# Retiming the miscellaneous PSUM fills of both attention layers, and moving three layer-0 weight loads into the norm phase

A Trainium2 kernel in raw Bass, reviewed for correctness before it was run.

## The reference

~~~python
import numpy as np
import jax
import jax.numpy as jnp
def _softmax(x, axis=-1):
    return jax.nn.softmax(x, axis=axis)
def _gelu(x):
    return jax.nn.gelu(x, approximate=True)
def _silu(x):
    return jax.nn.silu(x)
def _sigmoid(x):
    return jax.nn.sigmoid(x)
def _layernorm(x, axis=-1, eps=1e-05):
    m = jnp.mean(x, axis=axis, keepdims=True)
    v = jnp.var(x, axis=axis, keepdims=True)
    return (x - m) / jnp.sqrt(v + eps)
def _scatter_add(tgt, idx, src, axis=0):
    return tgt.at[idx].add(src)
def _segment_sum(src, seg, n):
    return jax.ops.segment_sum(src, seg, n)
kernel_name = 'mk_sandwich_d2_jaxref_r8_ec12b3'
def setup_inputs(seed: int=0):
    np.random.seed(seed)
    _w = jnp.asarray
    def _L0_attn_setup():
        import jax, jax.numpy as jnp
        import numpy as np
        HIDDEN = 256
        KEY_DIM = 256
        NUM_HEADS = 16
        HEAD_DIM = KEY_DIM // NUM_HEADS
        ROPE_THETA = 10000.0
        EPS = 1e-05
        def rms_norm(x, w, eps=EPS):
            var = jnp.mean(x * x, axis=-1, keepdims=True)
            return x * jax.lax.rsqrt(var + eps) * w
        def apply_rope(x, theta_base=ROPE_THETA):
            b, s, h, d = x.shape
            half = d // 2
            freqs = theta_base ** (jnp.arange(half, dtype=x.dtype) * (-2.0 / d))
            freqs = jnp.concatenate([freqs, freqs], axis=-1)
            pos = jnp.arange(s, dtype=x.dtype)
            ang = pos[:, None] * freqs[None, :]
            cos = jnp.cos(ang)[None, :, None, :]
            sin = jnp.sin(ang)[None, :, None, :]
            x_even = x[..., 0::2]
            x_odd = x[..., 1::2]
            x1 = jnp.concatenate([x_even, x_even], axis=-1)
            x2 = jnp.concatenate([x_odd, x_odd], axis=-1)
            even_mask = (jnp.arange(d) % 2 == 0)[None, None, None, :]
            return jnp.where(even_mask, cos * x1 - sin * x2, sin * x1 + cos * x2)
        key = jax.random.key(seed)
        ks = jax.random.split(key, 10)
        B, S = (2, 256)
        s_in = 1.0 / np.sqrt(HIDDEN)
        s_k = 1.0 / np.sqrt(KEY_DIM)
        return {'x': jax.random.normal(ks[0], (B, S, HIDDEN), dtype=jnp.float32), 'rms_w': jnp.ones((HIDDEN,), dtype=jnp.float32), 'wq': jax.random.normal(ks[1], (HIDDEN, KEY_DIM), dtype=jnp.float32) * s_in, 'bq': jnp.zeros((KEY_DIM,), dtype=jnp.float32), 'wk': jax.random.normal(ks[2], (HIDDEN, KEY_DIM), dtype=jnp.float32) * s_in, 'bk': jnp.zeros((KEY_DIM,), dtype=jnp.float32), 'wv': jax.random.normal(ks[3], (HIDDEN, KEY_DIM), dtype=jnp.float32) * s_in, 'bv': jnp.zeros((KEY_DIM,), dtype=jnp.float32), 'wo': jax.random.normal(ks[4], (KEY_DIM, HIDDEN), dtype=jnp.float32) * s_k, 'bo': jnp.zeros((HIDDEN,), dtype=jnp.float32)}
    _L0_attn_in = _L0_attn_setup()
    def _L0_ffn_setup():
        import jax, jax.numpy as jnp
        import numpy as np
        import math
        D_MODEL = 256
        D_FF = 1024
        NUM_EXPERTS = 8
        TOP_K = 2
        CAPACITY_FACTOR = 1.25
        BATCH, SEQ = (4, 256)
        def _moe_forward(x, Wg, w1, w2):
            B, T, d = x.shape
            S = B * T
            E, K = (NUM_EXPERTS, TOP_K)
            C = math.ceil(CAPACITY_FACTOR * S * K / E)
            xr = x.reshape(S, d)
            probs = jax.nn.softmax(xr @ Wg, axis=-1)
            gate_vals, expert_idx = jax.lax.top_k(probs, K)
            flat_e = expert_idx.reshape(-1)
            oh = jax.nn.one_hot(flat_e, E, dtype=jnp.int32)
            pos = jnp.sum((jnp.cumsum(oh, axis=0) - 1) * oh, axis=1)
            kept = pos < C
            i = jnp.arange(S * K)
            slot = i % K * S + i // K
            sentinel = S * K
            pos_w = jnp.where(kept, pos, C)
            dispatch_mask = jnp.full((E, C), sentinel, dtype=jnp.int32)
            dispatch_mask = dispatch_mask.at[flat_e, pos_w].set(slot.astype(jnp.int32), mode='drop')
            combine_weights = (gate_vals * kept.reshape(S, K)).T
            dispatched = xr[dispatch_mask.reshape(-1) % S].reshape(E, C, d)
            h = jax.nn.relu(jnp.einsum('ecd,edf->ecf', dispatched, w1))
            expert_out = jnp.einsum('ecf,efd->ecd', h, w2)
            rerouted = jnp.zeros((S * K + 1, d), dtype=expert_out.dtype)
            rerouted = rerouted.at[dispatch_mask.reshape(-1)].set(expert_out.reshape(-1, d))
            rerouted = rerouted[:-1].reshape(K, S, d)
            out = jnp.einsum('ks,ksm->sm', combine_weights, rerouted)
            return out.reshape(B, T, d)
        key = jax.random.key(seed)
        k1, k2, k3, k4 = jax.random.split(key, 4)
        x = jax.random.normal(k1, (BATCH, SEQ, D_MODEL), dtype=jnp.float32)
        Wg = jax.random.normal(k2, (D_MODEL, NUM_EXPERTS), dtype=jnp.float32) * 0.02
        w1 = jax.random.normal(k3, (NUM_EXPERTS, D_MODEL, D_FF), dtype=jnp.float32) * 0.02
        w2 = jax.random.normal(k4, (NUM_EXPERTS, D_FF, D_MODEL), dtype=jnp.float32) * 0.02
        return {'x': x, 'Wg': Wg, 'w1': w1, 'w2': w2}
    _L0_ffn_in = _L0_ffn_setup()
    def _L1_attn_setup():
        import jax, jax.numpy as jnp
        import numpy as np
        B, S, D, H = (2, 256, 256, 16)
        HD = D // H
        SCALE = 1.0 / np.sqrt(D).astype(np.float32)
        key = jax.random.key(seed)
        k1, k2, k3 = jax.random.split(key, 3)
        x = jax.random.normal(k1, (B, S, D), dtype=jnp.float32)
        W_qkv = jax.random.normal(k2, (3 * D, D), dtype=jnp.float32) * (1.0 / np.sqrt(D))
        W_proj = jax.random.normal(k3, (D, D), dtype=jnp.float32) * (1.0 / np.sqrt(D))
        return {'x': x, 'W_qkv': W_qkv, 'W_proj': W_proj}
    _L1_attn_in = _L1_attn_setup()
    def _L1_ffn_setup():
        import jax, jax.numpy as jnp
        import numpy as np
        N_EXPERTS = 8
        TOP_K = 2
        C = 256
        H = 128
        HS = 256
        B, T = (1, 64)
        SCALE = 0.02
        key = jax.random.key(seed)
        ks = jax.random.split(key, 10)
        x = jax.random.normal(ks[0], (B, T, C), dtype=jnp.float32)
        gate_w = jax.random.normal(ks[1], (N_EXPERTS, C), dtype=jnp.float32) * SCALE
        w_gate = jax.random.normal(ks[2], (N_EXPERTS, H, C), dtype=jnp.float32) * SCALE
        w_up = jax.random.normal(ks[3], (N_EXPERTS, H, C), dtype=jnp.float32) * SCALE
        w_down = jax.random.normal(ks[4], (N_EXPERTS, C, H), dtype=jnp.float32) * SCALE
        sh_gate = jax.random.normal(ks[5], (HS, C), dtype=jnp.float32) * SCALE
        sh_up = jax.random.normal(ks[6], (HS, C), dtype=jnp.float32) * SCALE
        sh_down = jax.random.normal(ks[7], (C, HS), dtype=jnp.float32) * SCALE
        se_gate_w = jax.random.normal(ks[8], (1, C), dtype=jnp.float32) * SCALE
        return {'x': x, 'gate_w': gate_w, 'w_gate': w_gate, 'w_up': w_up, 'w_down': w_down, 'sh_gate': sh_gate, 'sh_up': sh_up, 'sh_down': sh_down, 'se_gate_w': se_gate_w}
    _L1_ffn_in = _L1_ffn_setup()
    _d = {'L0_attn_x': _L0_attn_in['x'], 'L0_attn_rms_w': _L0_attn_in['rms_w'], 'L0_attn_wq': _L0_attn_in['wq'], 'L0_attn_bq': _L0_attn_in['bq'], 'L0_attn_wk': _L0_attn_in['wk'], 'L0_attn_bk': _L0_attn_in['bk'], 'L0_attn_wv': _L0_attn_in['wv'], 'L0_attn_bv': _L0_attn_in['bv'], 'L0_attn_wo': _L0_attn_in['wo'], 'L0_attn_bo': _L0_attn_in['bo'], 'L0_ffn_Wg': _L0_ffn_in['Wg'], 'L0_ffn_w1': _L0_ffn_in['w1'], 'L0_ffn_w2': _L0_ffn_in['w2'], 'L1_attn_W_qkv': _L1_attn_in['W_qkv'], 'L1_attn_W_proj': _L1_attn_in['W_proj'], 'L1_ffn_gate_w': _L1_ffn_in['gate_w'], 'L1_ffn_w_gate': _L1_ffn_in['w_gate'], 'L1_ffn_w_up': _L1_ffn_in['w_up'], 'L1_ffn_w_down': _L1_ffn_in['w_down'], 'L1_ffn_sh_gate': _L1_ffn_in['sh_gate'], 'L1_ffn_sh_up': _L1_ffn_in['sh_up'], 'L1_ffn_sh_down': _L1_ffn_in['sh_down'], 'L1_ffn_se_gate_w': _L1_ffn_in['se_gate_w']}
    _x0 = _d['L0_attn_x']
    _d['L0_attn_x'] = jax.random.normal(jax.random.fold_in(jax.random.key(seed), 1), (4, 512, 256), dtype=_x0.dtype)
    del _x0
    return _d
def reference(L0_attn_x, L0_attn_rms_w, L0_attn_wq, L0_attn_bq, L0_attn_wk, L0_attn_bk, L0_attn_wv, L0_attn_bv, L0_attn_wo, L0_attn_bo, L0_ffn_Wg, L0_ffn_w1, L0_ffn_w2, L1_attn_W_qkv, L1_attn_W_proj, L1_ffn_gate_w, L1_ffn_w_gate, L1_ffn_w_up, L1_ffn_w_down, L1_ffn_sh_gate, L1_ffn_sh_up, L1_ffn_sh_down, L1_ffn_se_gate_w):
    def _L0_attn_ref(x, rms_w, wq, bq, wk, bk, wv, bv, wo, bo):
        import jax, jax.numpy as jnp
        import numpy as np
        HIDDEN = 256
        KEY_DIM = 256
        NUM_HEADS = 16
        HEAD_DIM = KEY_DIM // NUM_HEADS
        ROPE_THETA = 10000.0
        EPS = 1e-05
        def rms_norm(x, w, eps=EPS):
            var = jnp.mean(x * x, axis=-1, keepdims=True)
            return x * jax.lax.rsqrt(var + eps) * w
        def apply_rope(x, theta_base=ROPE_THETA):
            b, s, h, d = x.shape
            half = d // 2
            freqs = theta_base ** (jnp.arange(half, dtype=x.dtype) * (-2.0 / d))
            freqs = jnp.concatenate([freqs, freqs], axis=-1)
            pos = jnp.arange(s, dtype=x.dtype)
            ang = pos[:, None] * freqs[None, :]
            cos = jnp.cos(ang)[None, :, None, :]
            sin = jnp.sin(ang)[None, :, None, :]
            x_even = x[..., 0::2]
            x_odd = x[..., 1::2]
            x1 = jnp.concatenate([x_even, x_even], axis=-1)
            x2 = jnp.concatenate([x_odd, x_odd], axis=-1)
            even_mask = (jnp.arange(d) % 2 == 0)[None, None, None, :]
            return jnp.where(even_mask, cos * x1 - sin * x2, sin * x1 + cos * x2)
        B, S, _ = x.shape
        residual = x
        xn = rms_norm(x, rms_w)
        q = (xn @ wq + bq).reshape(B, S, NUM_HEADS, HEAD_DIM)
        k = (xn @ wk + bk).reshape(B, S, NUM_HEADS, HEAD_DIM)
        v = (xn @ wv + bv).reshape(B, S, NUM_HEADS, HEAD_DIM)
        q = apply_rope(q)
        k = apply_rope(k)
        scores = jnp.einsum('bshd,bthd->bhst', q, k) / jnp.sqrt(jnp.asarray(HEAD_DIM, dtype=x.dtype))
        causal = jnp.tril(jnp.ones((S, S), dtype=bool))[None, None]
        scores = jnp.where(causal, scores, -jnp.inf)
        probs = jax.nn.softmax(scores, axis=-1)
        out = jnp.einsum('bhst,bthd->bshd', probs, v).reshape(B, S, KEY_DIM)
        return out @ wo + bo + residual
    def _L0_ffn_ref(x, Wg, w1, w2):
        import jax, jax.numpy as jnp
        import numpy as np
        import math
        D_MODEL = 256
        D_FF = 1024
        NUM_EXPERTS = 8
        TOP_K = 2
        CAPACITY_FACTOR = 1.25
        BATCH, SEQ = (4, 256)
        def _moe_forward(x, Wg, w1, w2):
            B, T, d = x.shape
            S = B * T
            E, K = (NUM_EXPERTS, TOP_K)
            C = math.ceil(CAPACITY_FACTOR * S * K / E)
            xr = x.reshape(S, d)
            probs = jax.nn.softmax(xr @ Wg, axis=-1)
            gate_vals, expert_idx = jax.lax.top_k(probs, K)
            flat_e = expert_idx.reshape(-1)
            oh = jax.nn.one_hot(flat_e, E, dtype=jnp.int32)
            pos = jnp.sum((jnp.cumsum(oh, axis=0) - 1) * oh, axis=1)
            kept = pos < C
            i = jnp.arange(S * K)
            slot = i % K * S + i // K
            sentinel = S * K
            pos_w = jnp.where(kept, pos, C)
            dispatch_mask = jnp.full((E, C), sentinel, dtype=jnp.int32)
            dispatch_mask = dispatch_mask.at[flat_e, pos_w].set(slot.astype(jnp.int32), mode='drop')
            combine_weights = (gate_vals * kept.reshape(S, K)).T
            dispatched = xr[dispatch_mask.reshape(-1) % S].reshape(E, C, d)
            h = jax.nn.relu(jnp.einsum('ecd,edf->ecf', dispatched, w1))
            expert_out = jnp.einsum('ecf,efd->ecd', h, w2)
            rerouted = jnp.zeros((S * K + 1, d), dtype=expert_out.dtype)
            rerouted = rerouted.at[dispatch_mask.reshape(-1)].set(expert_out.reshape(-1, d))
            rerouted = rerouted[:-1].reshape(K, S, d)
            out = jnp.einsum('ks,ksm->sm', combine_weights, rerouted)
            return out.reshape(B, T, d)
        return _moe_forward(x, Wg, w1, w2)
    def _L1_attn_ref(x, W_qkv, W_proj):
        import jax, jax.numpy as jnp
        import numpy as np
        B, S, D, H = (2, 256, 256, 16)
        HD = D // H
        SCALE = 1.0 / np.sqrt(D).astype(np.float32)
        b, s, d = x.shape
        qkv = x @ W_qkv.T
        q, k, v = jnp.split(qkv, 3, axis=-1)
        q = q.reshape(b, s, H, HD).transpose(0, 2, 1, 3)
        k = k.reshape(b, s, H, HD).transpose(0, 2, 1, 3)
        v = v.reshape(b, s, H, HD).transpose(0, 2, 1, 3)
        attn = jnp.einsum('bhqd,bhkd->bhqk', q, k) * SCALE
        causal = jnp.tril(jnp.ones((s, s), dtype=bool))
        attn = jnp.where(causal[None, None], attn, -jnp.inf)
        probs = jax.nn.softmax(attn, axis=-1)
        out = jnp.einsum('bhqk,bhkd->bhqd', probs, v)
        out = out.transpose(0, 2, 1, 3).reshape(b, s, d)
        return out @ W_proj.T
    def _L1_ffn_ref(x, gate_w, w_gate, w_up, w_down, sh_gate, sh_up, sh_down, se_gate_w):
        import jax, jax.numpy as jnp
        import numpy as np
        N_EXPERTS = 8
        TOP_K = 2
        C = 256
        H = 128
        HS = 256
        B, T = (1, 64)
        SCALE = 0.02
        Bb, Tt, Cc = x.shape
        xf = x.reshape(-1, Cc)
        scores = xf @ gate_w.T
        ew, ei = jax.lax.top_k(scores, TOP_K)
        ew = jax.nn.softmax(ew, axis=-1)
        x1 = jax.nn.silu(jnp.einsum('td,ehd->teh', xf, w_gate))
        x3 = jnp.einsum('td,ehd->teh', xf, w_up)
        expert_out = jnp.einsum('teh,edh->ted', x1 * x3, w_down)
        onehot = jax.nn.one_hot(ei, N_EXPERTS, dtype=ew.dtype)
        comb = jnp.einsum('ta,tae->te', ew, onehot)
        routed = jnp.einsum('te,ted->td', comb, expert_out)
        shared = jax.nn.silu(xf @ sh_gate.T) * (xf @ sh_up.T) @ sh_down.T
        sgate = jax.nn.sigmoid(xf @ se_gate_w.T)
        return (routed + sgate * shared).reshape(Bb, Tt, Cc)
    x = L0_attn_x
    x = x + _layernorm(_L0_attn_ref(_layernorm(x, axis=-1), L0_attn_rms_w, L0_attn_wq, L0_attn_bq, L0_attn_wk, L0_attn_bk, L0_attn_wv, L0_attn_bv, L0_attn_wo, L0_attn_bo), axis=-1)
    x = x + _layernorm(_L0_ffn_ref(_layernorm(x, axis=-1), L0_ffn_Wg, L0_ffn_w1, L0_ffn_w2), axis=-1)
    x = x + _layernorm(_L1_attn_ref(_layernorm(x, axis=-1), L1_attn_W_qkv, L1_attn_W_proj), axis=-1)
    x = x + _layernorm(_L1_ffn_ref(_layernorm(x, axis=-1), L1_ffn_gate_w, L1_ffn_w_gate, L1_ffn_w_up, L1_ffn_w_down, L1_ffn_sh_gate, L1_ffn_sh_up, L1_ffn_sh_down, L1_ffn_se_gate_w), axis=-1)
    return x
_drawn_inputs = setup_inputs
def setup_inputs(seed=0):
    import zlib
    import numpy as np
    out = dict(_drawn_inputs(seed))
    spreads = {'L0_attn_rms_w': (1.0, 0.2),
     'L0_attn_bq': (0.0, 0.1),
     'L0_attn_bk': (0.0, 0.1),
     'L0_attn_bv': (0.0, 0.1),
     'L0_attn_bo': (0.0, 0.1)}
    factors = {}
    for name, (base, spread) in spreads.items():
        noise = np.random.default_rng([zlib.crc32(name.encode()), seed]).standard_normal(out[name].shape)
        drawn = base * np.exp(spread * noise) if base else spread * noise
        out[name] = jnp.asarray(drawn.astype(out[name].dtype))
    for name, factor in factors.items():
        out[name] = (out[name] * factor).astype(out[name].dtype)
    return out
~~~

## The kernel before

This version passed the check below.

Parts that the change does not touch are left out, as marked.

~~~python
from contextlib import ExitStack
import numpy as np
import concourse.bass as bass
from concourse import mybir
F32 = mybir.dt.float32
BF16 = mybir.dt.bfloat16
F32R = mybir.dt.float32r
I32 = mybir.dt.int32
U32 = mybir.dt.uint32
ALU = mybir.AluOpType
ACT = mybir.ActivationFunctionType
AX_X = mybir.AxisListType.X
P = 128
BATCH, SEQ, D = 4, 512, 256
HEADS, HD = 16, 16
KC = D // P
TPB = SEQ // P
TILES = BATCH * TPB
PADT = 0
XT = TILES
GROUPS = 4
HPG = HEADS // GROUPS
STEPS = BATCH * GROUPS
EPS = 1e-5
NEG = -1e38
VW = 32
CLEAR = TPB
E0, FF, CAP = 8, 1024, 640
FC = FF // P
CT = CAP // P
SLOTS = E0 * CAP
E1, H1 = 8, 128
HB = E1 + 2
# ... lines 34 to 42 left out
class Joining:
    def __init__(self, nc, ctx, keep, tag, then_stats=True, shift=None):
        self.nc, self.keep, self.then_stats, self.shift = nc, keep, then_stats, shift
        sb = lambda n, shape: ctx.enter_context(nc.sbuf_tensor(f"{tag}_{n}", shape, F32))
        sem = lambda n: ctx.enter_context(nc.semaphore(f"{tag}_{n}"))
# ... lines 48 to 124 left out
PASSES = ((0, 0), (0, 1), (1, 0))
MAXES, PROBS = 11, 10
LAG = 3
A_BANKS, B_BANKS, M_BANKS = 3, 2, 2
STACKS = 3
EARLY = {"qk": [P, KC, 4, P], "rms_w": [P, KC], "bias": [P, 4], "rot1": [P, SEQ], "rot2": [P, SEQ]}
SECOND = {"v": [P, KC, D], "bias_v": [P, KC], "bias_o": [P, D], "o": [P, KC, D], "g": [P, KC, E0]}
DEEP = 2 * TPB
LATE = 13
LEAD = 96
TAIL = LEAD + 2 * HPG
def stack_buffers(sb, rope):
    q_tiles = HPG * (32 if rope else 64) // P
    return {"q_st": [sb(f"q_st{i}", [P, q_tiles, SEQ], F32R) for i in range(STACKS)],
            "k_st": [sb(f"k_st{i}", [P, HPG, SEQ], F32R) for i in range(STACKS)],
            "v": sb("v", [P, 2, TPB, HEADS, VW]), "nm": sb("nm", [P, TPB, TAIL], F32R)}
def need(eng, sem, count):
    if count > 0:
        eng.wait_ge(sem, count)
def max_work(k):
    if k < 4:
        return [(k, 3, 0)]
    if k < 8:
        return [(k - 4, 2, 0)]
    if k < 10:
        return [(2 * (k - 8), 1, 0), (2 * (k - 8) + 1, 1, 2 * P)]
    return [(h, 0, h * P) for h in range(HPG)]
def prob_work(k):
    if k < 4:
        return [(k, 0, 0)]
    if k < 8:
        return [(k - 4, 1, 0), (k - 4, 3, 3 * P)]
    return [(2 * (k - 8), 2, 0), (2 * (k - 8) + 1, 2, 2 * P)]
def prob_at(T, s):
    t, k = (T - 1, s - LAG) if s >= LAG else (T - 2, s - LAG + MAXES)
    return (t, k) if 0 <= t < STEPS and k < PROBS else None
def project_order(rope):
    return (0, 1, 2, 3) if rope else (0, 2, 1, 3)
PARTS = {"pr": 2, "v": 2, "out": 2, "lg": TPB}
def misc_plan(rope):
    start, done = {}, {}
    def put(name, T, s, done_T, done_s):
        start[name], done[name] = (T, s), (done_T, done_s)
    def early(name, T):
        put(name, T, 3, T, 5)
    def middle(name, T):
        put(name, T, 6, T, 8)
    def late(name, T):
        put(name, T, 10, T + 1, 1 if rope else 0)
    for t in range(STEPS):
        put(("nm", t, 0), t + 1, 2 if rope else 1, t + 1, 3 if rope else 2)
        put(("otr", t, 0), t + 2, 8, t + 2, 9)
    for b in range(1, BATCH):
        T = (b - 1) * GROUPS
        if b == 1:
            put(("yt", b, 0), T, 8, T, 9)
            put(("yt", b, 1), T, 9, T, 10)
        else:
            early(("yt", b, 0), T)
            middle(("yt", b, 1), T)
        pr = project_order(rope)
        late(("pr", b, pr[0]), T)
        early(("pr", b, pr[1]), T + 1)
        middle(("pr", b, pr[2]), T + 1)
        late(("pr", b, pr[3]), T + 1)
        middle(("v", b, 0), T + 3)
        late(("v", b, 1), T + 3)
    for b in range(BATCH - 1):
        T = (b + 1) * GROUPS
        early(("ot", b, 0), T + 2)
        middle(("ot", b, 1), T + 2)
        late(("out", b, 0), T + 2)
        early(("out", b, 1), T + 3)
    last = BATCH - 1
    first = [("yt", 0, 0), ("yt", 0, 1)] + [("pr", 0, j) for j in project_order(rope)]
    values = [("v", 0, 0), ("v", 0, 1)]
    first = first + values if rope else first[:4] + values + first[4:]
    final = [("ot", last, 0), ("ot", last, 1), ("out", last, 0), ("out", last, 1)]
    if rope:
        early(("gc", 0, 0), 3)
        early(("rt", 0, 0), 12)
        middle(("rt", 0, 1), 12)
        put(("lg", 0, 0), 12, 10, 13, 3)
        put(("rt", 1, 0), 13, 5, 13, 7)
        put(("rt", 1, 1), 13, 7, 13, 9)
        put(("lg", 1, 0), 13, 10, 14, 3)
        put(("ot", 2, 0), 14, 4, 14, 6)
        put(("rk", 0, 0), 14, 9, 15, 0)
        put(("rk", 1, 0), 16, 8, 17, 0)
        put(("rt", 2, 0), 16, 4, 16, 6)
        put(("rt", 2, 1), 16, 5, 16, 7)
        put(("lg", 2, 0), 17, 5, 17, 8)
        final = final[0:2] + [("rk", 2, 0)] + final[2:] + [("rt", last, 0), ("rt", last, 1), ("lg", last, 0), ("rk", last, 0)]
    order = first + sorted(start, key=lambda name: start[name]) + final
    fills_at, done_at = {}, {}
    for name in sorted(start, key=lambda name: start[name]):
        T, at = start[name]
        for part in range(PARTS.get(name[0], 1)):
            fills_at.setdefault((T + (at + part) // MAXES, (at + part) % MAXES), []).append((name, part))
        done_at.setdefault(done[name], []).append(name)
    return {name: (n % M_BANKS, n // M_BANKS) for n, name in enumerate(order)}, first, final, fills_at, done_at
def attention_phase(nc, keep, w, layer, route, w1=None, w2=None, early=None, stacks=None, wide=None, first=None):
    wide = wide or []
    rope = layer == 0
    scale = 2 * float(HD) ** -0.5 if rope else float(D) ** -0.5
    DIMS = HD // 2 if rope else HD
    PER_TILE = LEAD // (3 * DIMS)
    Q_TILES = HPG // PER_TILE
    TILE_HEADS = P // DIMS
    PT = 2 * HEADS // TILE_HEADS
    x, sub, mean, rstd, rin = keep["x"], keep["sub"], keep["mean"], keep["rstd"], keep["rin"]
    ident, identb, mask_q, minus_half = keep["ident"], keep["identb"], keep["mask_q"], keep["minus_half"]
    ORDER = project_order(rope)
    SHARED = TILE_HEADS // HPG
    FILL, FIRST, FINAL, FILLS_AT, DONE_AT = misc_plan(rope)
    held_sems = []
    with ExitStack() as ctx:
        def sb(name, shape, dt=F32):
            return ctx.enter_context(nc.sbuf_tensor(f"a{layer}_{name}", shape, dt))
        def psum(name, shape, dt=F32):
            return ctx.enter_context(nc.psum_tensor(f"a{layer}_{name}", shape, dt))
        def sem(name):
            held_sems.append(nc.alloc_semaphore(name=f"a{layer}_{name}"))
            return held_sems[-1]
        if not rope:
            w_qk = sb("w_qk", [P, KC, 4, P])
            w_v, w_o = sb("w_v", [P, KC, D]), sb("w_o", [P, KC, D])
        identr = sb("identr", [P, P], F32R)
        if rope:
            w_qk, w_v, w_o, w_g, rms_w = early["qk"], early["v"], early["o"], early["g"], early["rms_w"]
            bias, bias_v, bias_o, rot = early["bias"], early["bias_v"], early["bias_o"], (early["rot1"], early["rot2"])
            part = [sb("part_q", [P, 2, SEQ]), sb("part_k", [P, 2, SEQ])]
            resid = [sb(f"resid{i}", [P, TPB, D]) for i in range(2)]
            w_gc, ones_f = sb("w_gc", [P, KC, E0]), sb("ones_f", [P, P])
        y_t = sb("y_t", [P, KC, SEQ])
        hi, lo = [[sb(f"{n}{i}", [P, SEQ], F32R) for i in range(2)] for n in ("hi", "lo")]
        stacks = stacks or stack_buffers(sb, rope)
        q_st, k_st, v, nm = stacks["q_st"], stacks["k_st"], stacks["v"], stacks["nm"]
        probs = sb("probs", [P, PROBS, SEQ])
        nmax = sb("nmax", [P, 2, TPB, HPG])
        pv_sb = sb("pv_sb", [P, SEQ])
# ... lines 266 to 293 left out
        if rope:
# ... lines 295 to 310 left out
                         for b in range(2)]
            HALF = CAP // 2
            halves = [spare[2][:, m * HALF:(m + 1) * HALF] for m in range(6)]
            halves += [a[:, 0:HALF] for a in hi + lo] + [a[:, 0, 0:HALF] for a in q_st[0:2]]
            row_bias = sb("row_bias", [P, TPB])
            columns = resid[0][:, :, :].rearrange("p i d -> p (i d)")[:, 0:CAP]
            columns_ready, hot_e0, rows_hi, rows_lo = sem("columns_ready"), sem("hot_e0"), sem("rows_hi"), sem("rows_lo")
            bias_ready, tile_added = sem("bias_ready"), sem("tile_added")
            n_chain, n_var_ready, n_root = [[sem(f"{n}{i}") for i in range(2)] for n in ("n_chain", "n_var_ready", "n_root")]
            N_TILES = (slice(TPB, 2 * TPB), slice(2 * TPB, TILES))
            first_in, first_hi, first_lo, second_in = sem("first_in"), sem("first_hi"), sem("first_lo"), sem("second_in")
            route_consts, ry_ready, chain = sem("route_consts"), sem("ry_ready"), sem("chain")
            to_exp, exp_done, hot_ready = sem("to_exp"), sem("exp_done"), sem("hot_ready")
            slots_ready, scattered = sem("slots_ready"), first["scattered"]
        else:
            rows2 = [sb(f"rows2_{i}", [P, 2, D]) for i in range(DEEP)]
            c_stats, c_moments = sb("c_stats", [P, TPB, 6]), sb("c_moments", [P, 2, TPB, 2])
            c_var, c_inv = sb("c_var", [P, 2, TPB]), sb("c_inv", [P, TPB])
            gathered = [sem(f"gathered{i}") for i in range(DEEP)]
            scaled_done, summed, c_joined = sem("scaled_done"), sem("summed"), sem("c_joined")
            c_stats_done, c_moments_done, c_var_ready, c_root = [
                [sem(f"{n}{i}") for i in range(2)] for n in ("c_stats_done", "c_moments_done", "c_var_ready", "c_root")]
        SHARE = wide[0][1].shape[-1] // BATCH if wide else 1
        wide_raw = [sb(f"wide_raw{n}", [P, KC, SHARE]) for n in range(len(wide))]
        scratch = w["scratch"]
        def wide_cols(a, b):
            return a[:, :, b * SHARE:(b + 1) * SHARE]
        def bank(name):
            return ps_m[FILL[name][0]]
        def filled(eng, name):
            eng.wait_ge(m_full[FILL[name][0]], FILL[name][1] + 1)
        def emptied(eng, name):
            eng.wait_ge(m_free[FILL[name][0]], FILL[name][1] + 1)
        def free(name):
            return m_free[FILL[name][0]]
        def tile(a, n):
            return a[:, n, :]
        def flat(a):
            return a.rearrange("p i h -> p (i h)")
        block = ctx.enter_context(nc.Block())
        @block.sync
        def _(sp):
            if rope:
                for n in ("bias_o", "o", "g"):
                    sp.dma_start(early[n].ap(), w[n]).then_inc(keep["early_in"][n], 16)
            if not rope:
                for dst, src in ((w_qk[:, :, :, :], w["qk"]), (w_v[:, :, :], w["v"]), (w_o[:, :, :], w["o"])):
                    sp.dma_start(dst, src).then_inc(weights_in, 16)
            def load_wide(b):
                if b > 0:
                    sp.wait_ge(wide_lo, b * len(wide))
                for n, (src, _, _) in enumerate(wide):
                    sp.dma_start(wide_raw[n][:, :, :], wide_cols(src, b)).then_inc(wide_in, 16)
            def store_pieces(b, at):
                j = ORDER[at]
                sp.wait_ge(hi_done, b * PT + (at + 1))
                rows = slice(0, 2) if j < PT // 2 else slice(0, 3, 2)
                rest = 2 if j < PT // 2 else 1
                sp.dma_start(scratch[b % 2, j, rows].rearrange("r p s -> p r s"),
                             hi[at % 2][:, :].bitcast(F32).unsqueeze(1).to_broadcast([P, 2, SEQ]))\
                  .then_inc(pieces_out[at % 2], 16)
                sp.wait_ge(pieces, b * PT + (at + 1))
                sp.dma_start(scratch[b % 2, j, rest], lo[at % 2][:, :].bitcast(F32)).then_inc(pieces_out[at % 2], 16)
            def load_stacks(t):
                b, g = divmod(t, GROUPS)
                if t >= STACKS:
                    sp.wait_ge(b_full, (t - STACKS + 1) * PROBS)
                elif not rope or t == 2:
                    sp.wait_ge(cleared_rows, 1 if rope else t + 1)
                for which in range(2):
                    if g % SHARED == 0:
                        sp.wait_ge(pieces_out[which], 16 * b * PT + 32 * (g // SHARED + 1))
                    for h in range(HPG):
                        tile_no, at = divmod(g * HPG + h, TILE_HEADS)
                        rows = slice(h % PER_TILE * 3 * DIMS, (h % PER_TILE + 1) * 3 * DIMS)
                        dst = (q_st[t % STACKS][rows, h // PER_TILE, :], k_st[t % STACKS][rows, h, :])[which]
                        src = scratch[b % 2, which * (PT // 2) + tile_no].rearrange("r (d h) s -> r d h s", h=TILE_HEADS)
                        sp.dma_start(dst.bitcast(F32), src[:, :, at, :].rearrange("r d s -> (r d) s"))\
                          .then_inc(first_keys[h] if t == 0 and which == 1 else stacked[t % STACKS], 16)
            def clear_slots(first, last):
                for m in range(first, last):
                    e, at = divmod(m, 2)
                    slots = w["dispatched"][e * CAP:(e + 1) * CAP, :].rearrange("(p t) d -> p t d", t=CT)
                    a, n = at * CLEAR, min(CLEAR, CT - at * CLEAR)
                    sp.dma_start(slots[:, a:a + n, :], sub[:, TILES - CLEAR:TILES - CLEAR + n, :])\
                      .then_inc(keep["cleared"], 16)
            if wide:
# ... lines 398 to 427 left out
        def _(pool):
# ... lines 429 to 445 left out
            def turn(b, which):
                pool.wait_ge(rotated, b * 4 + 2 * which + 2)
                nc.gpsimd.tensor_tensor(part[which][:, 0, :], part[which][:, 0, :], part[which][:, 1, :],
                                        ALU.add).then_inc(turned, 1)
            def lower(b, which):
                pool.wait_ge(hi_done, b * 2 + which + 1)
                nc.gpsimd.tensor_tensor(lo[which][:, :], part[which][:, 0, :], hi[which][:, :].bitcast(F32),
                                        ALU.subtract).then_inc(pieces, 1)
            def root(which, b):
# ... lines 455 to 481 left out
            def residual(b, half):
                pool.wait_ge(scaled_rows, b * TPB + 2 * half + 2)
                rows = resid[b % 2][:, 2 * half:2 * half + 2, :]
                nc.gpsimd.tensor_tensor(rows, rows, bias_o[:, :].unsqueeze(1).to_broadcast([P, 2, D]),
                                        ALU.add).then_inc(resid_ready, 1)
            def first_lower(n):
# ... lines 488 to 491 left out
            def scatter(n, choices=(0, 1)):
# ... lines 493 to 495 left out
                for k in choices:
                    nc.gpsimd.indirect_dma_start(
                        out=w["dispatched"][:, :], out_offset=bass.IndirectOffsetOnAxis(ap=put_at[:, k, n:n + 1], axis=0),
                        in_=sub[:, n, :], in_offset=None, bounds_check=SLOTS - 1, oob_is_err=False).then_inc(scattered, 16)
            def slot_columns():
# ... lines 501 to 508 left out
            def gather(n):
                if n >= DEEP:
                    pool.wait_ge(summed, n - DEEP + 1)
                for k in range(2):
                    nc.gpsimd.indirect_dma_start(
                        out=rows2[n % DEEP][:, k, :], out_offset=None, in_=w["results"][:, :],
                        in_offset=bass.IndirectOffsetOnAxis(ap=get_at[:, k, n:n + 1], axis=0),
                        bounds_check=SLOTS - 1, oob_is_err=False).then_inc(gathered[n % DEEP], 16)
            def combine_root(which, b):
# ... lines 518 to 521 left out
            if rope:
# ... lines 523 to 532 left out
                route_tables()
                pool.wait_ge(keep["early_in"]["bias_o"], 16)
            else:
                for n in range(TPB + 1):
# ... lines 537 to 546 left out
            for T in range(STEPS + 2):
                b, g = divmod(T, GROUPS)
                for s in range(MAXES):
                    if s == 0 and 0 <= T - 2 < STEPS:
                        causal(T - 2, 1)
# ... lines 552 to 607 left out
        def _(act):
# ... lines 609 to 617 left out
            def upper(b, which):
                act.wait_ge(turned, b * 2 + which + 1)
                buffer_free(b, which)
                nc.scalar.copy(hi[which][:, :], part[which][:, 0, :]).then_inc(hi_done, 1)
            def upper_evac(b, j):
                name, at = ("pr", b, j), ORDER.index(j)
# ... lines 624 to 730 left out
            if rope:
                act.wait_ge(keep["early_in"]["rms_w"], 16)
            for c in range(KC):
                y_evac(0, c)
# ... lines 735 to 748 left out
            else:
                act.wait_ge(keep["early_in"]["bias_v"], 16)
            for T in range(STEPS + 2):
                b, g = divmod(T, GROUPS)
                for s in range(MAXES):
                    for name in DONE_AT.get((T, s), ()):
                        if name[0] == "nm":
# ... lines 756 to 809 left out
        def _(pe):
            def max_unit(t, k):
                n = t * MAXES + k
                ps = ps_a[n % A_BANKS]
                need(pe, a_free, n - A_BANKS + 1)
# ... lines 815 to 971 left out
            def fill_whole(name):
                for part in range(PARTS.get(name[0], 1)):
                    fill(name, part)
            if rope:
                turn_identity(nc, ps_b[1], ident, 4)
# ... lines 977 to 988 left out
            for name in FIRST[KC:]:
                if rope and name in (("pr", 0, 0), ("v", 0, 0)):
                    pe.wait_ge(keep["early_in"]["qk" if name[0] == "pr" else "v"], 16)
                fill_whole(name)
            if rope:
                for n in ("o", "g"):
                    pe.wait_ge(keep["early_in"][n], 16)
            pe.wait_ge(identr_ready, 1)
            turn_identity(nc, ps_b[1], ident, 30 if rope else 14)
            def late_turns(T, s):
                if rope and T == STEPS and LAG <= s:
                    pe.wait_ge(a_free, STEPS * MAXES)
                    turn_identity(nc, ps_a[0], ident, 2)
            FINAL_TURNS = {("ot", BATCH - 1, 0): 1, ("rk", 2, 0): 1, ("rt", BATCH - 1, 0): 1}
            TURNS = {(12, 9): 2, (12, 10): 2, (13, 0): 2, (13, 8): 2, (13, 9): 2, (15, 9): 3, (15, 10): 3}
            for T in range(STEPS + 2):
                for s in range(MAXES):
                    if T < STEPS:
                        if s == 0:
# ... lines 1008 to 1053 left out
        def _(dve):
# ... lines 1055 to 1063 left out
            def rotate(b, j):
                name = ("pr", b, j)
                filled(dve, name)
                if j % 2 == 0:
                    need(dve, pieces, (b - 1) * 2 + j // 2 + 1)
                nc.vector.scalar_tensor_tensor(part[j // 2][:, j % 2, :], bank(name)[:, :], bias[:, j:j + 1],
                                               rot[j % 2][:, :], ALU.add, ALU.mult).then_inc(free(name), 1)
                dve.wait_ge(free(name), FILL[name][1] + 1)
                dve.sem_inc(rotated, 1)
            def turn_first():
                dve.wait_ge(rotated, 4)
                dve.wait_ge(turned, 1)
                nc.vector.tensor_tensor(part[1][:, 0, :], part[1][:, 0, :], part[1][:, 1, :], ALU.add).then_inc(turned, 1)
            def lower_first():
                dve.wait_ge(hi_done, 2)
                dve.wait_ge(pieces, 1)
                nc.vector.tensor_tensor(lo[1][:, :], part[1][:, 0, :], hi[1][:, :].bitcast(F32),
                                        ALU.subtract).then_inc(pieces, 1)
            def lower_evac(b, j):
# ... lines 1083 to 1093 left out
            def unit_max(t, k):
                n = t * MAXES + k
                ps = ps_a[n % A_BANKS]
                dve.wait_ge(a_full, n + 1)
# ... lines 1098 to 1115 left out
            def split_max(t):
                dve.wait_ge(a_free, (t + 1) * MAXES)
                if t > 0:
                    filled(dve, ("nm", t - 1, 0))
# ... lines 1120 to 1329 left out
            if rope:
# ... lines 1331 to 1335 left out
                for n in ("bias", "rot1", "rot2"):
                    dve.wait_ge(keep["early_in"][n], 16)
                project_evac(0, 0)
                project_evac(0, 1)
# ... lines 1340 to 1372 left out
            for T in range(STEPS + 2):
                b, g = divmod(T, GROUPS)
                for s in range(MAXES):
                    if T < STEPS:
                        unit_max(T, s)
# ... lines 1378 to 1469 left out
def setup_phase(nc, keep, x_in, early, stacks, w):
    x, ident, identb = keep["x"], keep["ident"], keep["identb"]
    with ExitStack() as ctx:
        filled, built = ctx.enter_context(nc.semaphore("filled")), ctx.enter_context(nc.semaphore("built"))
        rows_zeroed = ctx.enter_context(nc.semaphore("rows_zeroed"))
        ones_put, owned = ctx.enter_context(nc.semaphore("ones_put")), ctx.enter_context(nc.semaphore("owned"))
# ... lines 1476 to 1478 left out
        def _(sp):
# ... lines 1480 to 1483 left out
            for n in EARLY:
                sp.dma_start(early[n].ap(), w[n]).then_inc(keep["early_in"][n], 16)
            load_rows(1)
        @block.scalar
# ... lines 1488 to 1503 left out
            for buf in (ident, identb, keep["mask_q"]):
                nc.gpsimd.memset(buf[:, :], 0.0).then_inc(filled, 1)
            pool.wait_ge(filled, 3)
            for m in (ident, identb):
                nc.gpsimd.affine_select(out=m[:, :], in_=m[:, :], compare_op=ALU.not_equal, fill=1.0, base=0,
                                        pattern=[[-1, P]], channel_multiplier=1).then_inc(built, 1)
            pool.wait_ge(built, 5)
            own = ident[:, LEAD:TAIL].rearrange("p (h c) -> p h c", c=2)
            nc.gpsimd.tensor_tensor(keep["own"][:, :], own[:, :, 0], own[:, :, 1], ALU.add).then_inc(owned, 1)
            nc.gpsimd.affine_select(out=keep["mask_q"][:, :], in_=keep["mask_q"][:, :], compare_op=ALU.is_ge, fill=NEG,
                                    base=0, pattern=[[-1, P]], channel_multiplier=1).then_inc(built, 1)
            nc.gpsimd.memset(keep["sub"][:, TILES - CLEAR:TILES, :], 0.0).then_inc(built, 1)
def norm_phase(nc, keep, stacks, x_in, early, w):
    x, mean, rstd, rin = keep["x"], keep["mean"], keep["rstd"], keep["rin"]
    lo, hi = 0, TPB
    with ExitStack() as ctx:
        def sb(n, shape, dt=F32):
            return ctx.enter_context(nc.sbuf_tensor(f"norm_{n}", shape, dt))
        def sem(n):
            return ctx.enter_context(nc.semaphore(f"norm_{n}"))
        ps_idle = ctx.enter_context(nc.psum_tensor("norm_idle", [P, SEQ], F32))
        stats = sb("stats", [P, TPB, 6])
        moments = sb("moments", [P, TPB, 2])
        var_rms = sb("var_rms", [P, TPB])
        minus_half = keep["minus_half"]
        chain, var_ready, root_ready = sem("chain"), sem("var_ready"), sem("root_ready")
        stack_zeroed = sem("stack_zeroed")
        block = ctx.enter_context(nc.Block())
        @block.tensor
        def _(pe):
            turn_identity(nc, ps_idle, keep["ident"], 14)
        @block.sync
        def _(sp):
            def load_rows(b):
                sp.dma_start(x[:, PADT + b * TPB:PADT + (b + 1) * TPB, :],
                             x_in[b].rearrange("(n p) d -> p n d", p=P)).then_inc(keep["x_loaded"][b], 16)
            def load_second(n):
                sp.dma_start(early[n].ap(), w[n]).then_inc(keep["early_in"][n], 16)
            for n in ("v", "bias_v"):
                load_second(n)
            for b in range(2, BATCH):
                load_rows(b)
        @block.scalar
        def _(act):
            k = stacks["k_st"][1]
            nc.scalar.copy(k[0:LEAD, :, :], keep["level"][0:LEAD, 0:1].unsqueeze(1).to_broadcast([LEAD, HPG, SEQ]))\
                .then_inc(stack_zeroed, 1)
            act.wait_ge(stack_zeroed, 1)
        @block.gpsimd
        def _(pool):
            pool.wait_ge(var_ready, 1)
            nc.gpsimd.tensor_tensor(rin[:, lo:hi], var_rms[:, :], minus_half[:, :].to_broadcast([P, TPB]),
                                    ALU.pow).then_inc(root_ready, 1)
        @block.vector
        def _(dve):
            done = [0]
            def after(ins):
                done[0] += 1
                ins.then_inc(chain, 1)
                dve.wait_ge(chain, done[0])
            for n in range(TPB):
                if n % TPB == 0:
                    dve.wait_ge(keep["x_loaded"][n // TPB], 16)
                last = nc.vector.bn_stats(stats[:, n, :], x[:, lo + n, :])
            after(last)
            for n in range(TPB):
                last = nc.vector.bn_aggr(moments[:, n, :], stats[:, n, :])
            after(last)
            nc.vector.tensor_scalar(var_rms[:, :], moments[:, :, 1], 1.0 + EPS, EPS * EPS, ALU.mult,
                                    ALU.add).then_inc(var_ready, 1)
            nc.vector.tensor_scalar(rstd[:, lo:hi], moments[:, :, 1], EPS, None, ALU.add).then_inc(var_ready, 1)
            after(nc.vector.tensor_copy(mean[:, lo:hi], moments[:, :, 0]))
            dve.wait_ge(root_ready, 1)
def keep_all(nc, ctx):
    def sb(name, shape, dt=F32):
        return ctx.enter_context(nc.sbuf_tensor(f"kept_{name}", shape, dt))
    return {"x": sb("x", [P, XT, D]), "sub": sb("sub", [P, XT, D]), "mean": sb("mean", [P, XT]),
            "rstd": sb("rstd", [P, XT]), "rin": sb("rin", [P, XT]), "ident": sb("ident", [P, P]),
            "identb": sb("identb", [P, P], BF16), "mask_q": sb("mask_q", [P, P], BF16),
            "shift": sb("shift", [P, 2, TILES]), "minus_half": sb("minus_half", [P, 1]), "first": sb("first", [P, 1]), "level": sb("level", [P, 2]), "own": sb("own", [P, HPG]),
            "gate": ctx.enter_context(nc.semaphore("gate"))}
def rotation_tables():
    d = np.arange(P) // HEADS
    freqs = np.float32(10000.0) ** (d.astype(np.float32) * np.float32(-2.0 / HD))
    ang = (np.arange(SEQ, dtype=np.float32)[None, :] * freqs[:, None].astype(np.float32)).astype(np.float32)
# ... lines 1589 to 1595 left out
def expert_phase(nc, keep, w, w1, w2, first):
    ident = keep["ident"]
    PAIR = 2
    HALF = CAP // 2
    U_FILLS, T_FILLS, O_FILLS = 2 * FC, -(-KC * CT // 4), CT
    U_BANKS, T_BANKS, O_BANKS = 4, 2, 2
    W2_AT = 5
    with ExitStack() as ctx:
        def sb(n, shape, dt=F32):
            return ctx.enter_context(nc.sbuf_tensor(f"exp_{n}", shape, dt))
        def sem(n):
            return ctx.enter_context(nc.semaphore(f"exp_{n}"))
        def banks(n, count):
            return [ctx.enter_context(nc.psum_tensor(f"exp_ps_{n}{i}", [P, SEQ], F32)) for i in range(count)]
# ... lines 1610 to 1615 left out
        FIRST = (0, 2, 1, 3)
# ... lines 1617 to 1675 left out
        def _(pool):
            pool.sem_inc(w1_ready, 1)
            pool.wait_ge(u_full, 2)
            for n in range(LATE, TILES):
                for k in range(2):
                    nc.gpsimd.indirect_dma_start(
                        out=dispatched[:, :], out_offset=bass.IndirectOffsetOnAxis(ap=first["put_at"][:, k, n:n + 1], axis=0),
                        in_=keep["sub"][:, n, :], in_offset=None, bounds_check=SLOTS - 1,
                        oob_is_err=False).then_inc(first["scattered"], 16)
# ... lines 1685 to 1804 left out
def dense_phase(nc, keep, w, wide, out):
    x, sub, mean, rstd, ident = keep["x"], keep["sub"], keep["mean"], keep["rstd"], keep["ident"]
    NE = E1 + 1
    NR = NE + NE % 2
    LO_AT = 16
    BLOCKS = BATCH * HB
    H_BUFS = 4
    DOWN_LAG = 3
    with ExitStack() as ctx:
        def sb(n, shape, dt=F32):
            return ctx.enter_context(nc.sbuf_tensor(f"dense_{n}", shape, dt))
        def psum(n, shape, dt=F32):
            return ctx.enter_context(nc.psum_tensor(f"dense_{n}", shape, dt))
        def sem(n):
            return ctx.enter_context(nc.semaphore(f"dense_{n}"))
        def pair(n, shape):
            return [sb(f"{n}_{part}", shape, F32R) for part in ("hi", "lo")]
        (_, *w_gate), (_, *w_up) = wide
        w_r, w_r_raw = sb("w_r", [P, KC, 2, NR], F32R), sb("w_r_raw", [P, KC, NR])
# ... lines 1824 to 1983 left out
        def _(pe):
# ... lines 1985 to 2046 left out
            def down(m):
# ... lines 2048 to 2052 left out
                pe.wait_ge(h_hi, m + 1)
                for part, rows in ((0, 0), (1, 0), (0, 1)):
                    if rows == 1:
                        pe.wait_ge(h_lo, m + 1)
                    for i in range(TPB):
                        last = nc.tensor.matmul(ps_d[b % 2][i // 2][:, i % 2 * D:(i % 2 + 1) * D],
                                                h[rows][:, m % H_BUFS, i * P:(i + 1) * P], w_down[part][:, n, :],
                                                start=(n == 0 and i % 2 == 0 and part + rows == 0),
                                                stop=(n == HB - 1 and rows == 1), skip_group_check=True)
                        if m == BLOCKS - 1 and i % 2 == 1 and rows == 1:
# ... lines 2063 to 2230 left out
def program(nc, io, out):
    with ExitStack() as ctx:
        keep = keep_all(nc, ctx)
        scratch = [nc.dram_tensor(f"scratch{i}", (2, n, 3, P, SEQ), F32, kind="Internal").ap() for i, n in enumerate((2, 4))]
        dispatched = nc.dram_tensor("dispatched", ((E0 + 1) * CAP, D), F32, kind="Internal").ap()
        results = nc.dram_tensor("results", (SLOTS, D), F32, kind="Internal").ap()
        mix_rows = nc.dram_tensor("mix_rows", (BATCH, E1 + 1, SEQ), F32, kind="Internal").ap()
        keep["cleared"] = ctx.enter_context(nc.semaphore("cleared"))
        keep["x_loaded"] = [ctx.enter_context(nc.semaphore(f"x_loaded{b}")) for b in range(BATCH)]
        keep["early_in"] = {n: ctx.enter_context(nc.semaphore(f"early_{n}")) for n in EARLY | SECOND}
        keep["first_rows"] = ctx.enter_context(nc.semaphore("first_rows"))
        keep["table_in"] = ctx.enter_context(nc.semaphore("table_in"))
        route = {"gates": ctx.enter_context(nc.sbuf_tensor("gates", [P, 2, TILES], F32)),
                 "get_at": ctx.enter_context(nc.sbuf_tensor("get_at", [P, 2, TILES], U32))}
        with ExitStack() as moe:
            first_expert = {"banks": [moe.enter_context(nc.psum_tensor(f"shared{i}", [P, SEQ], F32)) for i in range(4)],
                            "put_at": moe.enter_context(nc.sbuf_tensor("put_at", [P, 2, TILES], U32)),
                            "scattered": moe.enter_context(nc.semaphore("scattered"))}
            w1 = {part: moe.enter_context(nc.sbuf_tensor(f"w1_{part}", [P, KC, FF], F32 if part == "raw" else F32R))
                  for part in ("raw", "hi", "lo")}
            w1["rows"] = moe.enter_context(nc.sbuf_tensor("exp_rows0", [P, CT, D], F32))
            w2 = {"raw": moe.enter_context(nc.sbuf_tensor("w2_raw", [P, FC, D], F32))}
# ... lines 2253 to 2255 left out
            with ExitStack() as soon:
                early = {n: soon.enter_context(nc.sbuf_tensor(f"early_{n}", shape, F32))
                         for n, shape in (EARLY | SECOND).items()}
                stacks = stack_buffers(lambda n, shape, dt=F32: soon.enter_context(nc.sbuf_tensor(f"a0_{n}", shape, dt)), True)
                setup_phase(nc, keep, io["x"], early, stacks, first)
                norm_phase(nc, keep, stacks, io["x"], early, first)
                attention_phase(nc, keep, first, 0, route, w1, w2, early, stacks, first=first_expert)
            w2["both"] = moe.enter_context(nc.sbuf_tensor("w2_both", [P, FC, 2, D], F32R))
            w2 |= {"hi": w2["both"][:, :, 0, :], "lo": w2["both"][:, :, 1, :]}
            expert_phase(nc, keep, experts, w1, w2, first_expert)
        wide = [(io[f"m1_{n}"], *(ctx.enter_context(nc.sbuf_tensor(f"w_{n}_{part}", [P, KC, HB * H1], F32R))
                                  for part in ("hi", "lo"))) for n in ("gate", "up")]
        attention_phase(nc, keep, {n[3:]: a for n, a in io.items() if n.startswith("a1_")}
                        | {"scratch": scratch[1], "results": results}, 1, route, wide=wide)
        dense_phase(nc, keep, {n[3:]: a for n, a in io.items() if n.startswith("m1_")} | {"mix_rows": mix_rows}, wide, out)
def laid_out(inputs):
# ... lines 2272 to 2278 left out
    r["a0_bias_v"], r["a0_bias_o"] = chunked(g["bv"]), np.tile(g["bo"][None], (P, 1))
# ... lines 2280 to 2294 left out
def kernel(**inputs):
# ... lines 2296 to 2299 left out
    io = {n[3:]: nc.dram_tensor(n, v.shape, mybir.dt.from_np(v.dtype), kind="ExternalInput").ap()
          for n, v in arrays.items()}
    out = nc.dram_tensor("out", (BATCH, SEQ, D), F32, kind="ExternalOutput").ap()
# ... lines 2303 to 2305 left out
~~~

## The change

The plan for the two miscellaneous PSUM banks is spaced more evenly: early, middle and late jobs start at slots 2, 5 and 8 of a step (1, 5 and 8 in the second layer), and each is evacuated two slots later in the same step. All parts of a job are now issued in one slot instead of one part per slot, and no late job spills into the next step. The loads of `bias_o`, `o` and `g` move to the end of the norm phase's sync queue so that they start earlier.

~~~diff
--- before.py
+++ after.py
@@ -164,14 +164,15 @@
 def misc_plan(rope):
     start, done = {}, {}
     def put(name, T, s, done_T, done_s):
         start[name], done[name] = (T, s), (done_T, done_s)
+    places = (2, 5, 8) if rope else (1, 5, 8)
     def early(name, T):
-        put(name, T, 3, T, 5)
+        put(name, T, places[0], T, places[0] + 2)
     def middle(name, T):
-        put(name, T, 6, T, 8)
+        put(name, T, places[1], T, places[1] + 2)
     def late(name, T):
-        put(name, T, 10, T + 1, 1 if rope else 0)
+        put(name, T, places[2], T, places[2] + 2)
     for t in range(STEPS):
         put(("nm", t, 0), t + 1, 2 if rope else 1, t + 1, 3 if rope else 2)
         put(("otr", t, 0), t + 2, 8, t + 2, 9)
     for b in range(1, BATCH):
@@ -219,9 +220,9 @@
     fills_at, done_at = {}, {}
     for name in sorted(start, key=lambda name: start[name]):
         T, at = start[name]
         for part in range(PARTS.get(name[0], 1)):
-            fills_at.setdefault((T + (at + part) // MAXES, (at + part) % MAXES), []).append((name, part))
+            fills_at.setdefault((T, at), []).append((name, part))
         done_at.setdefault(done[name], []).append(name)
     return {name: (n % M_BANKS, n // M_BANKS) for n, name in enumerate(order)}, first, final, fills_at, done_at
 def attention_phase(nc, keep, w, layer, route, w1=None, w2=None, early=None, stacks=None, wide=None, first=None):
     wide = wide or []
@@ -349,11 +350,8 @@
             return a.rearrange("p i h -> p (i h)")
         block = ctx.enter_context(nc.Block())
         @block.sync
         def _(sp):
-            if rope:
-                for n in ("bias_o", "o", "g"):
-                    sp.dma_start(early[n].ap(), w[n]).then_inc(keep["early_in"][n], 16)
             if not rope:
                 for dst, src in ((w_qk[:, :, :, :], w["qk"]), (w_v[:, :, :], w["v"]), (w_o[:, :, :], w["o"])):
                     sp.dma_start(dst, src).then_inc(weights_in, 16)
             def load_wide(b):
@@ -1542,8 +1540,10 @@
             for n in ("v", "bias_v"):
                 load_second(n)
             for b in range(2, BATCH):
                 load_rows(b)
+            for n in ("bias_o", "o", "g"):
+                load_second(n)
         @block.scalar
         def _(act):
             k = stacks["k_st"][1]
             nc.scalar.copy(k[0:LEAD, :, :], keep["level"][0:LEAD, 0:1].unsqueeze(1).to_broadcast([LEAD, HPG, SEQ]))\
~~~

## The check

The check is the build for the chip, then a run in the instruction-level simulator with its race detector on. The run must end, and the outputs must be finite and agree with the reference within bounds. The ways it can end:

A. it passes
B. a data race: two accesses to the same memory (SBUF, PSUM or DRAM) that nothing orders, a PSUM bank conflict among them
C. a semaphore race: a wait that different increments can meet, or an increment or clear that is not ordered with a wait and can change what the wait sees
D. deadlock or hang: instructions wait on each other for ever, whether the build finds the cycle, the simulator stops, or the run times out
E. NaN or inf turns up in an output or on the way
F. wrong values: finite, but they differ from the reference by more than the check allows
G. a read of memory that was never written or still holds another tile's data, or an access out of bounds
H. the build refuses the kernel: no space, an operand or instruction that the hardware rules do not allow, or a check of the builder such as low-precision accumulation
I. the chip stops the program with an error

## The review, before the run

**DMA move.** `load_second(n)` issues the same `early[n].ap()` from `w[n]` and increments the same `keep["early_in"][n]` by 16. Both phases receive `first` as `w`. Each of the three semaphores still gets exactly 16 once, and the waits on `bias_o`, `o` and `g` are unchanged. The buffers live in the `soon` stack, which spans both phases. Safe.

**Bank rotation, steady state.** Fill n uses bank n % 2, so it needs fill n-2 evacuated. In layer 0 a full step now reads:
- `nm` 2→3, early 2→4, middle 5→7, `otr` 8→9, late 8→10.
- Middle needs `nm` (3), `otr` needs early (4), late needs middle (7).
- The next `nm` needs `otr` (9), and the next early needs late (10).

All are met in time. Ties sort stably, with `nm` and `otr` inserted first. Layer 1, with early at 1→3, works the same way.

**Hand-placed router jobs, T=12 to 17.**
- `lg` 0 now issues its four parts at (12,10). Its bank is next wanted by `rt` (1,0) at (13,5), after its evacuation at (13,3).
- `ot` (2,0) at (14,4) follows `lg` 1, evacuated at (14,3).
- At T=14 `out` (2,0) now sorts before `rk` 0. So `rk` 0 at (14,9) needs `otr` 12, evacuated in the same slot (14,9). This is tight and depends on the order inside a slot.

**Data dependencies between jobs, b ≥ 2.** `yt` chunks run at 2→4 and 5→7, and the first `pr` at 8. Both chunks of `y_t` are evacuated before the projection. `ot` 2→4 (4→6 for `ot` (2,0)) and 5→7 precede `out` at 8. Good.

**Data dependencies, b = 1.** This batch does not use the helpers for its transposes:

`put(("yt", b, 0), T, 8, T, 9)`
`put(("yt", b, 1), T, 9, T, 10)`

These lines are unchanged. Next comes `late(("pr", b, pr[0]), T)` with T = 0. Before the change that put the projection at (0,10), after both transposes had been issued. Now `places[2]` is 8 in both layers, so it starts at (0,8).

Sorting by start gives `yt` (1,0) at (0,8), `pr` (1,0) at (0,8), then `yt` (1,1) at (0,9). With eight entries in layer 0's `first`, their order numbers are:
- 8: bank 0, use 4
- 9: bank 1, use 4
- 10: bank 0, use 5

`fills_at[(0,8)]` holds `yt` (1,0), then `pr` part 0, then `pr` part 1. `yt` (1,1) sits in `fills_at[(0,9)]`.

The projection contracts over D = 256, that is both chunks of `y_t` (`[P, KC, SEQ]`, KC = 2). Chunk 1 of batch 1 reaches `y_t` only through the `yt` (1,1) fill and its evacuation. If a part is one contraction chunk, part 1 needs it; if a part is a column half, both parts do. Either way the tensor queue must wait for that evacuation while still at (0,8).

The evacuating engine waits in `filled` for `m_full[0]` to reach 6. Only the `yt` (1,1) fill raises it that far, and that fill stands later in the same in-order tensor stream. That is a cycle: `pr` (1,0) waits for the evacuation, the evacuation for the fill, and the fill for `pr` (1,0).

The body of `fill` is not shown. The earlier version passed with the race detector on and with one `y_t` shared by all batches, so the first projection of a batch must wait on a count that includes chunk 1. Whether that count is a `y_t` semaphore or `m_free[0]` ≥ 6, nothing else can supply it. Were the wait absent, the projection would mix batch 1's chunk 0 with batch 0's chunk 1, giving a race or wrong values.

Bank 1 itself is no obstacle, because `v` (0,1) frees it. Merging the parts into one slot does not cause this by itself: part 1 would then sit at (0,9) behind or beside `yt` (1,1), while its evacuation would still be out of reach for part 0's column-half form.

**Least trust.** The late projection of batch 1 at T = 0, placed against its own transposes.

**Numerics, shapes, space.** No operand, dtype or allocation changes.

A 4%, B 3%, C 1%, D 88%, E 0.5%, F 2%, G 0.5%, H 1%, I 0%.

Forecast: D

## The result

The version deadlocked.

~~~text
DeadlockException: Deadlock detected!
simulate(): machine quiescent with 35 timeline(s) still parked — deadlock:
  core 0 I-1491: parked on DeviceAcquire { device: Engine { engine: PE, component: WAIT_STAGE }, role: OTHER, parts: DeviceParts { mask: 65535, mode: 0 } }
  core 0 I-1491: parked on SemWait { wait: SyncWait { sync_type: semaphore, id: 140, ant_name: Some("a0_m_free0"), wait_mode: sem_ge_imm, wait_value: Some(6), wait_reg: None }, receive_overhead_ns: 29 }
  core 0 I-1492: parked on DeviceAcquire { device: Engine { engine: PE, component: WAIT_STAGE }, role: OTHER, parts: DeviceParts { mask: 65535, mode: 0 } }
  core 0 I-1494: parked on DeviceAcquire { device: Engine { engine: PE, component: WAIT_STAGE }, role: OTHER, parts: DeviceParts { mask: 65535, mode: 0 } }
  core 0 I-1496: parked on DeviceAcquire { device: Engine { engine: PE, component: WAIT_STAGE }, role: OTHER, parts: DeviceParts { mask: 65535, mode: 0 } }
  core 0 I-219: parked on SemWait { wait: SyncWait { sync_type: semaphore, id: 144, ant_name: Some("a0_hi_done"), wait_mode: sem_ge_imm, wait_value: Some(3), wait_reg: None }, receive_overhead_ns: 0 }
  core 0 I-3527: parked on SemWait { wait: SyncWait { sync_type: semaphore, id: 155, ant_name: Some("a0_a_full"), wait_mode: sem_ge_imm, wait_value: Some(10), wait_reg: None }, receive_overhead_ns: 11 }
  core 0 I-416: parked on SemWait { wait: SyncWait { sync_type: semaphore, id: 142, ant_name: Some("a0_rotated"), wait_mode: sem_ge_imm, wait_value: Some(6), wait_reg: None }, receive_overhead_ns: 35 }
  core 0 I-418: parked on DeviceAcquire { device: Engine { engine: Pool, component: WAIT_STAGE }, role: OTHER, parts: DeviceParts { mask: 65535, mode: 0 } }
  core 0 I-420: parked on DeviceAcquire { device: Engine { engine: Pool, component: WAIT_STAGE }, role: OTHER, parts: DeviceParts { mask: 65535, mode: 0 } }
  core 0 I-422: parked on DeviceAcquire { device: Engine { engine: Pool, component: WAIT_STAGE }, role: OTHER, parts: DeviceParts { mask: 65535, mode: 0 } }
  core 0 I-424: parked on DeviceAcquire { device: Engine { engine: Pool, component: WAIT_STAGE }, role: OTHER, parts: DeviceParts { mask: 65535, mode: 0 } }
  core 0 I-426: parked on DeviceAcquire { device: Engine { engine: Pool, component: WAIT_STAGE }, role: OTHER, parts: DeviceParts { mask: 65535, mode: 0 } }
  core 0 I-428: parked on DeviceAcquire { device: Engine { engine: Pool, component: WAIT_STAGE }, role: OTHER, parts: DeviceParts { mask: 65535, mode: 0 } }
[cut]
~~~

## The repair

A later version passed the same check. Against the failing version:

~~~diff
--- before.py
+++ after.py
@@ -165,19 +165,22 @@
     start, done = {}, {}
     def put(name, T, s, done_T, done_s):
         start[name], done[name] = (T, s), (done_T, done_s)
     places = (2, 5, 8) if rope else (1, 5, 8)
     def early(name, T):
         put(name, T, places[0], T, places[0] + 2)
     def middle(name, T):
         put(name, T, places[1], T, places[1] + 2)
     def late(name, T):
-        put(name, T, places[2], T, places[2] + 2)
+        if T > 0:
+            put(name, T, places[2], T, places[2] + 2)
+        else:
+            put(name, T, 10, T + 1, 1)
     for t in range(STEPS):
         put(("nm", t, 0), t + 1, 2 if rope else 1, t + 1, 3 if rope else 2)
         put(("otr", t, 0), t + 2, 8, t + 2, 9)
     for b in range(1, BATCH):
         T = (b - 1) * GROUPS
         if b == 1:
             put(("yt", b, 0), T, 8, T, 9)
             put(("yt", b, 1), T, 9, T, 10)
         else:
~~~

## Why

The cause is the pairing of two placements in `misc_plan`. The new `late` uses `put(name, T, places[2], T, places[2] + 2)`, and `places[2]` is 8 in both layers. Batch 1's transposes are placed by hand and stayed where they were:

`put(("yt", b, 0), T, 8, T, 9)`
`put(("yt", b, 1), T, 9, T, 10)`

For `b == 1`, T is 0. `late(("pr", b, pr[0]), T)` therefore starts the first projection at (0,8), one slot before the transpose of the second chunk of `y_t`. Before the change it started at (0,10).

The numbers follow from the plan. `FIRST` has eight entries, 0 to 7. Sorting by start gives `yt` (1,0) number 8, `pr` (1,0) number 9 and `yt` (1,1) number 10. With `(n % M_BANKS, n // M_BANKS)`, number 10 is bank 0, use 5. Waiting with `emptied` for that job means `m_free[0]` at 6, and the tool names exactly this: PE parked on `a0_m_free0` with `wait_value: Some(6)`.

Another job could wait for the same value. Number 12, in step T = 1, reuses bank 0 and needs six evacuations first. The other waits exclude it. `a0_a_full` at 10 is not met, and `dve.wait_ge(a_full, n + 1)` makes that n = 9, so unit 9 of T = 0 is not done.

In code order on PE, the `pr` (1,0) fill at (0,8) comes first and the `yt` (1,1) fill at (0,9) second. On the evacuating engine, the evacuation of `yt` (1,1) is listed at (0,10) and must first see bank 0 full for the sixth time. PE, at the projection, waits for that evacuation. The evacuation waits for the transpose, which stands behind the projection in PE's own stream. Neither can move.

The other printed waits come after this. `a0_rotated` at 6 is `turn(1, 0)`, from `b * 4 + 2 * which + 2`. `a0_hi_done` at 3 fits `store_pieces(1, 0)`, with PT = 2. Both need batch 1's projection.

The repair gives `late` a branch. For T = 0 it uses `put(name, T, 10, T + 1, 1)`, and for T > 0 it keeps the new slots. The order becomes `yt` (1,0) 8, `yt` (1,1) 9, `pr` (1,0) 10. The transpose at (0,9) is now ahead of the projection at (0,10), so the wait has a producer earlier in the stream. This cures the cycle: no wait is removed or weakened. Only batch 1's first projection calls `late` with T = 0, so no other job changes its slot. Batches 2 and 3 were safe, since their transposes use `early` and `middle`.

The issue of all parts in one slot through `setdefault((T, at), [])` and the move of the `bias_o`, `o` and `g` loads are not involved. Both remain in the version that passed.

Two things are not settled. The evidence does not say whether PE stood before the first or the second part of the projection. The printed output is cut and shows no wait on `a0_m_full0`, so the evacuating engine's side is inferred from the plan. Layer 1 has the same slots for T = 0 and by the same count the same cycle, but this run never reached it.

## On a chip

The chip would very likely hang too, ending in an execution timeout, because the cycle lies in the program's own semaphore waits. The Trainium skill's TensorE page says that only weight loads are pulled ahead and that matmuls stay in program order, so the later transpose could not pass the waiting projection; its page on debugging hangs lists unsatisfiable waits as a usual cause.

## The review in hindsight

The review was right, on cause and on letter. The deciding step was to treat batch 1 apart from batches 2 and 3, see that its two `yt` lines were unchanged, and number the jobs: "10: bank 0, use 5". From that it gave "`m_free[0]` ≥ 6" as one of two possible waits, and that is the value the tool printed.

One remark is inexact. On splitting the parts over slots it says part 1 "would then sit at (0,9) behind or beside `yt` (1,1)". `fills_at` is filled in the order of the sorted starts, so the projection's part at (0,9) would be listed ahead of `yt` (1,1), and the cycle would stand whichever part holds the wait. The conclusion that merging the parts is not the cause still holds, and the repair confirms it by keeping the merge.

## What to carry to other kernels

When a helper that places work in a static schedule gets new slots, look for entries of the same chain that are placed by hand and did not move with it, first and last trips above all. For each consumer, check that its producer stands earlier in the same in-order engine stream, not only that the banks rotate freely. Where each use of a bank raises its semaphore once, numbering the jobs by bank and use gives the value of each wait on that semaphore, and so shows which job's evacuation has to supply it.
